# A change to a kernel

A Trainium2 kernel in raw Bass. Each change is traced through the code before it is run; then its result is given, and at the end why.

## The inputs

From the reference program:

~~~python
kernel_name = 'mk_decoder_postln_d1_seqx_r8_b4d205'
~~~

The reference program's inputs, by name, type and shape:

~~~text
x: float32 [32, 64, 128]
ctx_1024: float32 [32, 64, 128]
L0_attn_Wqkv: float32 [384, 128]
L0_attn_Wout: float32 [128, 128]
L0_xattn_Wq: float32 [128, 128]
L0_xattn_bq: float32 [128]
L0_xattn_Wk: float32 [128, 128]
L0_xattn_bk: float32 [128]
L0_xattn_Wv: float32 [128, 128]
L0_xattn_bv: float32 [128]
L0_xattn_Wo: float32 [128, 128]
L0_xattn_bo: float32 [128]
L0_ffn_Wr: float32 [128, 8]
L0_ffn_W1: float32 [8, 128, 512]
L0_ffn_b1: float32 [8, 512]
L0_ffn_W2: float32 [8, 512, 128]
L0_ffn_b2: float32 [8, 128]
~~~

## The kernel

This version passes the check below. Parts that the changes do not touch are left out, as marked.

~~~python
from contextlib import ExitStack
import concourse.bass as bass
from concourse import mybir
import numpy as np
F32 = mybir.dt.float32
ALU = mybir.AluOpType
ACT = mybir.ActivationFunctionType
AX = mybir.AxisListType
P = 128
BATCH, SEQ, D = 32, 64, 128
PAIRS = BATCH // 2
HEADS, DH = 16, 8
SCALE = 1.0 / float(np.sqrt(DH))
SOFTMAX_EPS = 1e-6
CLIP_FLOOR = float(np.exp(-50.0))
LN_EPS = 1e-5
E = 8
FF = 512
FJ = FF // P
# ... lines 20 to 22 left out
ESLOT = PAIRS * PSLOT
DSLOT = E * PSLOT
BSLOT = E * CAP
A, B = 0, 1
def need(eng, sem, count):
    if isinstance(count, int) and count <= 0:
        return
    eng.wait_ge(sem, count)
def capped(n):
    return min(n, PAIRS) if isinstance(n, int) else n
def peeled(eng, count, body, first=1):
    for m in range(first):
        body(m)
    with eng.Fori(first, count) as m:
        body(m)
# ... lines 38 to 45 stand in the diff
        run(i)
    for i in range(PAIRS, PAIRS + 3):
        run(i)
def decoder_kernel(nc, t_in, out):
    with ExitStack() as ctx:
        def sb(name, shape):
            return ctx.enter_context(nc.sbuf_tensor(name, shape, F32))
        def sem(name):
            return ctx.enter_context(nc.semaphore(name))
        def sem2(name):
            return [sem(name + "_self"), sem(name + "_cross")]
        xT = sb("xT", [P, PAIRS * P])
        cT = sb("cT", [P, PAIRS * P])
        xnat = sb("xnat", [P, PAIRS, D])
        x1b_all = sb("x1b_all", [P, PAIRS, D])
        x2_all = sb("x2_all", [P, PAIRS, D])
        logits = sb("logits", [P, PAIRS, E])
        ident = sb("ident", [P, P])
        hmask = sb("hmask", [P, 4, SEQ])
        before = sb("before", [P, P])
        rank = sb("rank", [P, E])
        slotno = sb("slotno", [P, PSLOT])
# ... lines 68 to 75 stand in the diff
        bv_cols = sb("bv_cols", [P, P])
        bo_all = sb("bo_all", [P, D])
        wr = sb("wr", [P, E])
        b1 = sb("b1", [P, E, FJ])
        b2 = sb("b2", [P, E])
        mhalf = sb("mhalf", [P, 1])
        xs = [sb(f"xs{n}", [P, 2, 2, SEQ]) for n in (A, B)]
# ... lines 83 to 96 stand in the diff
        VE = [sb(f"VE{n}", [P, 1]) for n in (A, B)]
        RS = [sb(f"RS{n}", [P, 1]) for n in (A, B)]
        XN = [sb(f"XN{n}", [P, D]) for n in (A, B)]
        x2T = sb("x2T", [P, P])
        rmax = sb("rmax", [P, PAIRS])
# ... lines 102 to 110 left out
        x2s = [sb(f"x2s{n}", [P, D]) for n in range(2)]
# ... lines 112 to 114 left out
        w2 = [sb(f"w2_{n}", [P, FJ, D]) for n in range(2)]
        HT = [sb(f"HT{n}", [P, FJ, ESLOT]) for n in range(2)]
        yg_in = [sb(f"yg_in{n}", [P, 4, BSLOT]) for n in range(2)]
        yg = [sb(f"yg{n}", [P, 4, P]) for n in range(2)]
        res = [sb(f"res{n}", [P, D]) for n in range(2)]
        bank = [ctx.enter_context(nc.psum_tensor(f"bank{n}", [P, 512], F32)) for n in range(8)]
        S_bank = [bank[0], bank[1]]
        PT_bank = [bank[2], bank[3]]
        QV_bank = bank[4]
        K_bank = bank[5]
        O_bank = bank[6]
# ... lines 126 to 140 stand in the diff
        ye_done = [sem("ye_done0"), sem("ye_done1")]
        h_done, h_ready_act, h_ready_dve = sem("h_done"), sem("h_ready_act"), sem("h_ready_dve")
        y_ready = [sem("yexp_ready0"), sem("yexp_ready1")]
        x2s_ready = [sem("x2s_ready0"), sem("x2s_ready1")]
        d_done = [sem("d_done0"), sem("d_done1")]
        buf_ready = [sem("buf_ready0"), sem("buf_ready1")]
        ygin_ready = [sem("ygin_ready0"), sem("ygin_ready1")]
        ygt_done = [sem("ygt_done0"), sem("ygt_done1")]
        yg_ready = [sem("yg_ready0"), sem("yg_ready1")]
        c_done = [sem("c_done0"), sem("c_done1")]
        fr_ready, fst, fmv = [sem("fr0"), sem("fr1")], [sem("fst0"), sem("fst1")], [sem("fmv0"), sem("fmv1")]
        fve, frs, res_ready = [sem("fve0"), sem("fve1")], [sem("frs0"), sem("frs1")], [sem("res0"), sem("res1")]
        router, rz_ready, rexp_ready = sem("router"), sem("rz_ready"), sem("rexp_ready")
        chosen_ready, pos_done, disp_ready, gdisp_ready = sem("chosen_ready"), sem("pos_done"), sem("disp_ready"), sem("gdisp_ready")
# ... lines 155 to 161 stand in the diff
            def load(dst, name, s, view=None):
                src = t_in[name] if view is None else view
                sp.dma_start(dst, src).then_inc(s, 16)
                return 1
            half = PAIRS * P // 8
            n = load(xT[:, 0:half], "xT", first_in, t_in["xT"][:, 0:half])
            n += load(wq[A][:], "wq_self", first_in) + load(wk[A][:], "wk_self", first_in)
# ... lines 169 to 179 stand in the diff
            def weights(e, k):
                sp.dma_start(w1[k][:], t_in["w1"][bass.ds(e, 1)].rearrange("o c f -> c (o f)")).then_inc(w_in[k], 16)
                sp.dma_start(w2[k][:], t_in["w2"][bass.ds(e, 1)].rearrange("o (j p) c -> p (o j) c", p=P)).then_inc(w_in[k], 16)
            weights(0, 0)
            weights(1, 1)
# ... lines 185 to 188 left out
            with sp.Fori(0, PAIRS // 2) as m:
                for k in range(2):
                    sp.wait_ge(res_ready[k], m + 1)
                    sp.dma_start(out[bass.ds(2 * m + k, 1)].rearrange("o t c -> t (o c)"), res[k][:]).then_inc(out_done, 16)
            sp.wait_ge(out_done, 16 * PAIRS)
        @block.gpsimd
        def _(pool):
            for n in (A, B):
                nc.gpsimd.memset(QZ[n][:], 0.0)
                nc.gpsimd.memset(VB[n][:], 0.0)
# ... lines 199 to 210 stand in the diff
                need(pool, k_done[n], u)
                src = xt_view[n][:, bass.ds(u, 1)].rearrange("p o b k -> p (o b) k")
                nc.gpsimd.tensor_copy(xs[n][:], src.unsqueeze(2).broadcast_to([P, 2, 2, SEQ])).then_inc(xs_ready[n], 1)
# ... lines 214 to 235 stand in the diff
                nc.gpsimd.tensor_copy(x2s[k][:], x2_all[:, bass.ds(p, 1)].rearrange("p o c -> p (o c)"))\
                    .then_inc(x2s_ready[k], 1)
            for k in range(2):
                copy_x2(k, k)
            with pool.Fori(1, PAIRS // 2) as m:
# ... lines 241 to 248 left out
            def copy_yg(p, k):
                d = yg_in[k][:].rearrange("p n (e s) -> p n e s", s=CAP)
                for b in range(2):
                    nc.gpsimd.tensor_copy(d[:, b], yv[:, bass.ds(p, 1), b].rearrange("p o e s -> p (o e) s"))
                    last = nc.gpsimd.tensor_copy(d[:, 2 + b], gv[:, bass.ds(p, 1), b].rearrange("p o e s -> p (o e) s"))
                last.then_inc(ygin_ready[k], 1)
# ... lines 255 to 267 left out
        def _(act):
            def spread_queries(n, u):
                need(act, qv_done[n], u + 1)
                need(act, s_done[n], 2 * u)
                for g in range(4):
                    r = slice(32 * g, 32 * g + 32)
                    src = QV_bank[r, 0:P].rearrange("p (b q) -> p b q", b=2)
                    if n == A:
                        last = nc.scalar.activation(QZ[n][r, :, g], src, ACT.Copy)
                    else:
                        last = nc.scalar.activation(QZ[n][r, :, g], src, ACT.Identity, bias=bias[r, 0:1])
# ... lines 279 to 289 stand in the diff
                nc.scalar.activation(PZ[n][:, b], PZ[n][:, b], ACT.Exp, scale=SCALE).then_inc(p_ready[n], 1)
            def turned_probs(n, u, b):
                need(act, t_done[n], 2 * u + b + 1)
# ... lines 293 to 303 stand in the diff
                    need(act, qv_done[B], u)
                    nc.scalar.activation(x1T[:].rearrange("p b q -> p (b q)"), Y_bank[:, P:2 * P], ACT.Copy)\
                        .then_inc(xt_ready[n], 1)
                else:
                    need(act, lg_done, u)
                    nc.scalar.activation(x2T[:], Y_bank[:, P:2 * P], ACT.Copy).then_inc(xt_ready[n], 1)
            def keep_logits(u):
                need(act, lg_done, u + 1)
                nc.scalar.activation(logits[:, bass.ds(u, 1)].rearrange("p o e -> p (o e)"), Y_bank[:, 2 * P:2 * P + E],
# ... lines 313 to 343 stand in the diff
            bufv = buf[:].rearrange("p e (u s) -> p u e s", s=PSLOT)
            with act.Fori(0, PAIRS // 2) as m:
                act.wait_ge(d_done[0], m + 1)
                nc.scalar.activation(bufv[:, bass.ds(2 * m, 1)].rearrange("p o e s -> p (o e) s"),
                                     bank[0][:, 0:DSLOT].rearrange("p (e s) -> p e s", s=PSLOT), ACT.Copy).then_inc(buf_ready[0], 1)
            def hidden(e, k, j, m):
                act.wait_ge(h_done, FJ * e + j + 1)
                if not isinstance(m, int) or m > 0:
                    act.wait_ge(ye_done[k], m)
                nc.scalar.activation(HT[k][:, j], bank[j][:, 0:ESLOT], ACT.Relu,
                                     bias=b1[:, bass.ds(e, 1), j]).then_inc(h_ready_act, 1)
            def experts(m):
                for k in range(2):
# ... lines 357 to 362 left out
                    nc.scalar.activation(yexp[:, bass.ds(2 * m, 1)].rearrange("p o s -> p (o s)"), bank[4][:, 0:ESLOT],
                                         ACT.Identity, bias=b2[:, bass.ds(2 * m, 1)]).then_inc(y_ready[0], 1)
# ... lines 365 to 367 left out
            def keep_turned(m):
                for k in range(2):
                    act.wait_ge(ygt_done[k], m + 1)
                    need(act, c_done[k], m)
                    nc.scalar.activation(yg[k][0:BSLOT].rearrange("p n c -> p (n c)"), bank[k][0:BSLOT, :], ACT.Copy)\
                        .then_inc(yg_ready[k], 1)
            peeled(act, PAIRS // 2, keep_turned)
        @block.tensor
        def _(pe):
# ... lines 377 to 405 stand in the diff
                need(pe, km_ready[n], u + 1)
                need(pe, z_ready[n], 2 * u + b)
                for gp in range(2):
                    last = mm(S_bank[n][:, 256 * gp:256 * gp + 256], QZ[n][:, b, 2 * gp:2 * gp + 2], KM[n][:, b],
# ... lines 410 to 416 stand in the diff
                last.then_inc(t_done[n], 1)
# ... lines 418 to 525 stand in the diff
            pe.wait_ge(bo_ready, 1)
            pipeline(pe, iteration)
            pe.wait_ge(chosen_ready, 1)
            mm(bank[6][:, 0:PAIRS * E], before[:], chosen[:].rearrange("p u e -> p (u e)"), start=True, stop=True)\
                .then_inc(pos_done, 1)
            pe.wait_ge(disp_ready, 1)
            def dispatch(m):
                for k in range(2):
                    need(pe, x2s_ready[k], m + 1)
                    need(pe, buf_ready[k], m)
                    mm(bank[k][:, 0:DSLOT], x2s[k][:], disp[:, bass.ds(2 * m + k, 1)].rearrange("p o e s -> p (o e s)"),
# ... lines 537 to 547 left out
            def down(e, k, m):
# ... lines 549 to 552 left out
                for j in range(FJ):
                    last = mm(bank[4 + k][:, 0:ESLOT], w2[k][:, j], HT[k][:, j], start=(j == 0), stop=(j == FJ - 1))
                last.then_inc(ye_done[k], 1)
# ... lines 556 to 567 left out
            def turn_pair(k, m):
# ... lines 569 to 571 left out
                for n in range(4):
                    last = nc.tensor.transpose(bank[k][0:BSLOT, P * n:P * n + P], yg_in[k][:, n], ident[:])
                last.then_inc(ygt_done[k], 1)
            def combine(k, m):
                pe.wait_ge(yg_ready[k], m + 1)
                need(pe, fr_ready[k], m)
                for b in range(2):
                    last = mm(bank[6 + k][:, 0:D], yg[k][0:BSLOT, 2 + b], yg[k][0:BSLOT, b], start=(b == 0), stop=(b == 1))
                last.then_inc(c_done[k], 1)
# ... lines 581 to 592 left out
        def _(dve):
            V = nc.vector
            def mask_keys(n, u):
                need(dve, k_done[n], u + 1)
                need(dve, s_done[n], 2 * u)
                src = K_bank[:, 0:P].rearrange("p (b k) -> p b k", b=2)
                if n == A:
                    V.tensor_tensor(KM[n][:], src.unsqueeze(2).broadcast_to([P, 2, 4, SEQ]), headed(hmask[:], 2), ALU.mult)\
                        .then_inc(km_ready[n], 1)
                else:
                    for b in range(2):
                        last = V.scalar_tensor_tensor(KM[n][:, b], headed(src[:, b], 4), bias[:, 1:2], hmask[:],
                                                      ALU.add, ALU.mult)
                    last.then_inc(km_ready[n], 1)
            def row_max(n, u, b):
                need(dve, s_done[n], 2 * u + b + 1)
                V.tensor_reduce(MX[n][:, b], S_bank[n][:].rearrange("p (h k) -> p h k", k=SEQ), AX.X, ALU.max)\
                    .then_inc(mx_ready[n], 1)
            def less_max(n, u, b):
                need(dve, mx_ready[n], 2 * u + b + 1)
# ... lines 613 to 639 stand in the diff
                    x = xnat[:, bass.ds(u, 1)]
                else:
                    need(dve, x1b_ready, u + 1)
                    x = x1b_all[:, bass.ds(u, 1)]
                V.tensor_tensor(R[n][:], Y_bank[:, 0:D], x.rearrange("p o c -> p (o c)"), ALU.add).then_inc(r_ready[n], 1)
                need(dve, r_ready[n], u + 1)
                V.bn_stats(ST[n][:], R[n][:]).then_inc(st_ready[n], 1)
                dve.wait_ge(rest_in, 16 * REST)
                need(dve, st_ready[n], u + 1)
                V.bn_aggr(MV[n][:], ST[n][:]).then_inc(mv_ready[n], 1)
                need(dve, mv_ready[n], u + 1)
                V.tensor_scalar(VE[n][:], MV[n][:, 1:2], LN_EPS, None, ALU.add).then_inc(ve_ready[n], 1)
            def layer_norm(n, u):
                need(dve, rs_ready[n], u + 1)
                need(dve, xt_done[n], u)
                need(dve, x1b_ready if n == A else x2_kept, u)
                V.tensor_scalar(XN[n][:], R[n][:], MV[n][:, 0:1], RS[n][:], ALU.subtract, ALU.mult)\
                    .then_inc(xn_ready[n], 1)
# ... lines 658 to 696 stand in the diff
                count[0] += 1
                ins.then_inc(router, 1)
                dve.wait_ge(router, count[0])
            wide = lambda t: t[:].unsqueeze(2).broadcast_to([P, PAIRS, E])
            dve.wait_ge(lg_ready, PAIRS)
            then(V.tensor_reduce(rmax[:], logits[:], AX.X, ALU.max))
            V.tensor_tensor(rz[:], logits[:], wide(rmax), ALU.subtract).then_inc(rz_ready, 1)
            dve.wait_ge(rexp_ready, 1)
            then(V.tensor_reduce(rmax[:], prob[:], AX.X, ALU.add))
            then(V.reciprocal(rmax[:], rmax[:]))
            then(V.tensor_tensor(prob[:], prob[:], wide(rmax), ALU.mult))
            left = prob
            for k in range(TOPK):
                then(V.tensor_reduce(rmax[:], left[:], AX.X, ALU.max))
# ... lines 711 to 718 left out
            V.tensor_tensor(chosen[:], pick[0][:], pick[1][:], ALU.add).then_inc(chosen_ready, 1)
# ... lines 720 to 724 left out
            V.tensor_tensor(disp[:].rearrange("p u e s -> p (u e) s"), headed(slotno[:], PAIRS * E),
                            flat(place).unsqueeze(2).broadcast_to([P, PAIRS * E, PSLOT]), ALU.is_equal).then_inc(disp_ready, 1)
# ... lines 727 to 732 left out
            V.tensor_tensor(gdisp[:].rearrange("p u e s -> p (u e) s"), disp[:].rearrange("p u e s -> p (u e) s"),
                            flat(gate).unsqueeze(2).broadcast_to([P, PAIRS * E, PSLOT]), ALU.mult).then_inc(gdisp_ready, 1)
# ... lines 735 to 745 left out
            def odd_result(m):
                dve.wait_ge(ye_done[1], m + 1)
                V.tensor_scalar(yexp[:, bass.ds(2 * m + 1, 1)].rearrange("p o s -> p (o s)"), bank[5][:, 0:ESLOT],
                                b2[:, bass.ds(2 * m + 1, 1)], None, ALU.add).then_inc(y_ready[1], 1)
# ... lines 750 to 753 left out
            def sum_stats(k, m):
                dve.wait_ge(c_done[k], m + 1)
                need(dve, res_ready[k], m)
                V.tensor_tensor(R[k][:], bank[6 + k][:, 0:D], x2_all[:, bass.ds(2 * m + k, 1)].rearrange("p o c -> p (o c)"),
                                ALU.add).then_inc(fr_ready[k], 1)
                dve.wait_ge(fr_ready[k], m + 1)
                V.bn_stats(ST[k][:], R[k][:]).then_inc(fst[k], 1)
                dve.wait_ge(rest_in, 16 * REST)
                dve.wait_ge(fst[k], m + 1)
                V.bn_aggr(MV[k][:], ST[k][:]).then_inc(fmv[k], 1)
                dve.wait_ge(fmv[k], m + 1)
                V.tensor_scalar(VE[k][:], MV[k][:, 1:2], LN_EPS, None, ALU.add).then_inc(fve[k], 1)
            def finish(m):
                for k in range(2):
                    sum_stats(k, m)
                for k in range(2):
                    dve.wait_ge(frs[k], m + 1)
                    need(dve, out_done, 32 * m)
                    V.tensor_scalar(res[k][:], R[k][:], MV[k][:, 0:1], RS[k][:], ALU.subtract, ALU.mult)\
                        .then_inc(res_ready[k], 1)
            peeled(dve, PAIRS // 2, finish)
FIRST = 6
REST = 17
def kernel(x, ctx_1024, L0_attn_Wqkv, L0_attn_Wout, L0_xattn_Wq, L0_xattn_bq, L0_xattn_Wk, L0_xattn_bk, L0_xattn_Wv,
           L0_xattn_bv, L0_xattn_Wo, L0_xattn_bo, L0_ffn_Wr, L0_ffn_W1, L0_ffn_b1, L0_ffn_W2, L0_ffn_b2):
# ... lines 779 to 787 stand in the diff
    tok, batch = row % SEQ, row // SEQ
    hh = (row // DH) % 4
    f = np.float32
    slot = np.where(batch[:, None, None] == np.arange(2)[None, :, None], np.arange(CAP)[None, None, :], -2)
    arrays = {
        "xT": c(x.reshape(PAIRS * P, D).T),
# ... lines 794 to 803 stand in the diff
        "w1": c(np.asarray(L0_ffn_W1)), "w2": c(np.asarray(L0_ffn_W2)),
        "b1": c(np.asarray(L0_ffn_b1).reshape(E, FJ, P).transpose(2, 0, 1)),
# ... lines 806 to 811 stand in the diff
    }
    nc = bacc.Bacc("TRN2", target_bir_lowering=False, num_devices=1)
    t_in = {k: nc.dram_tensor(f"in_{k}", v.shape, F32, kind="ExternalInput").ap() for k, v in arrays.items()}
    out = nc.dram_tensor("out", (PAIRS, P, D), F32, kind="ExternalOutput").ap()
    decoder_kernel(nc, t_in, out)
    r = run_bass_kernel_spmd(nc, [{f"in_{k}": v for k, v in arrays.items()}], core_ids=[0])
    return r.results[0]["out"].reshape(BATCH, SEQ, D)
~~~

## The check

Each version is built for the chip and then run in the instruction-level simulator with its race detector on. The run must end, and the outputs must be finite and agree with the reference within bounds. A version can fail by a data race, a semaphore race, a deadlock, NaN or inf, wrong values, a read of memory that it has not written, or a refusal by the build. The simulator fills memory that was never written with NaN and refuses most reads of bytes that still belong to an earlier tile.

## Change 1, to the kernel above

~~~diff
--- before.py
+++ after.py
@@ -38,8 +38,7 @@
 def pipeline(eng, iteration):
     def run(i):
         live = lambda u: not isinstance(u, int) or 0 <= u < PAIRS
-        units = (i, i - 2, i - 1, i - 3)
-        iteration(*[u if live(u) else None for u in units])
+        iteration(*[u if live(u) else None for u in (i, i - 1, i - 2, i - 3)])
     for i in range(4):
         run(i)
     with eng.Fori(4, PAIRS) as i:
@@ -68,8 +67,8 @@
         wq = [sb("wq_self", [P, D]), sb("wq_cross", [P, D])]
         wk = [sb("wk_self", [P, D]), sb("wk_cross", [P, D])]
         wv = [sb("wv_self", [P, D]), sb("wv_cross", [P, D])]
-        wo = [sb("wo_self", [P, 2, D]), sb("wo_cross", [P, 2, D])]
-        wo_full = sb("wo_full", [P, D])
+        wo = [sb("wo_self", [P, D]), sb("wo_cross", [P, D])]
+        ones_sel = sb("ones_sel", [P, 2, 32])
         bias = sb("bias", [P, 4])
         bo_row = sb("bo_row", [1, D])
         ones_row = sb("ones_row", [1, P])
@@ -83,14 +82,13 @@
         x1T = sb("x1T", [P, 2, SEQ])
         QZ = [sb(f"QZ{n}", [P, 2, 4, SEQ]) for n in (A, B)]
         KM = [sb(f"KM{n}", [P, 2, 4, SEQ]) for n in (A, B)]
-        VB = [sb(f"VB{n}", [P, 2, 2, 2, 2, 18]) for n in (A, B)]
+        VB = [sb(f"VB{n}", [P, 8, 96]) for n in (A, B)]
         MX = [sb(f"MX{n}", [P, 2, 8]) for n in (A, B)]
         PZ = [sb(f"PZ{n}", [P, 2, 8, SEQ]) for n in (A, B)]
         PT = [sb(f"PT{n}", [P, 2, 4, P]) for n in (A, B)]
-        DEN = [sb(f"DEN{n}", [P, 8, 2]) for n in (A, B)]
-        REC = [sb(f"REC{n}", [P, 8, 2]) for n in (A, B)]
-        ON = [sb(f"ON{n}", [P, 8, 2, 8]) for n in (A, B)]
-        OT = [sb(f"OT{n}", [P, 2, SEQ]) for n in (A, B)]
+        DEN = sb("DEN", [P, P])
+        REC = [sb(f"REC{n}", [P, P]) for n in (A, B)]
+        ON = [sb(f"ON{n}", [P, P]) for n in (A, B)]
         R = [sb(f"R{n}", [P, D]) for n in (A, B)]
         ST = [sb(f"ST{n}", [P, 6]) for n in (A, B)]
         MV = [sb(f"MV{n}", [P, 2]) for n in (A, B)]
@@ -126,15 +124,15 @@
         Y_bank = bank[7]
         first_in, rest_in, out_done = sem("first_in"), sem("rest_in"), sem("out_done")
         w_in = [sem("w_in0"), sem("w_in1")]
-        zero_ready, ones_ready, bv_ready = sem("zero_ready"), sem("ones_ready"), sem("bv_ready")
+        zero_ready, bv_ready = sem("zero_ready"), sem("bv_ready")
         bo_sum, bo_ready = sem("bo_sum"), sem("bo_ready")
         xs_ready = sem2("xs_ready")
         qv_done, k_done = sem2("qv_done"), sem2("k_done")
         qz_ready, vb_ready, km_ready = sem2("qz_ready"), sem2("vb_ready"), sem2("km_ready")
         s_done, mx_ready, z_ready, p_ready = sem2("s_done"), sem2("mx_ready"), sem2("z_ready"), sem2("p_ready")
+        clip_ready = sem("clip_ready")
         t_done, pt_ready, pv_done = sem2("t_done"), sem2("pt_ready"), sem2("pv_done")
-        den_ready, rec_ready, on_ready = sem2("den_ready"), sem2("rec_ready"), sem2("on_ready")
-        ot_done, ot_ready, y_done = sem2("ot_done"), sem2("ot_ready"), sem2("y_done")
+        den_ready, rec_ready, on_ready, y_done = sem("den_ready"), sem2("rec_ready"), sem2("on_ready"), sem2("y_done")
         r_ready, st_ready, mv_ready, ve_ready = sem2("r_ready"), sem2("st_ready"), sem2("mv_ready"), sem2("ve_ready")
         rs_ready, xn_ready, xt_done, xt_ready = sem2("rs_ready"), sem2("xn_ready"), sem2("xt_done"), sem2("xt_ready")
         x1b_ready, x2_kept, lg_done, lg_ready = sem("x1b_ready"), sem("x2_kept"), sem("lg_done"), sem("lg_ready")
@@ -155,7 +153,6 @@
         def headed(ap, n):
             return ap.unsqueeze(1).broadcast_to([ap.shape[0], n, *ap.shape[1:]])
         xt_view = [t[:, :].rearrange("p (u b k) -> p u b k", b=2, k=SEQ) for t in (xT, cT)]
-        O_view = O_bank[:, 0:288].rearrange("p (n g h d) -> p n g h d", n=8, g=2, h=2)
         block = ctx.enter_context(nc.Block())
         @block.sync
         def _(sp):
@@ -169,11 +166,11 @@
             n += load(wv[A][:], "wv_self", first_in) + load(hmask[:], "hmask", first_in)
             n += load(ident[:], "ident", first_in)
             assert n == FIRST
-            n = load(wo[A][:], "wo_self", rest_in) + load(xnat[:], "xnat", rest_in)
+            n = load(wo[A][:], "wo_self", rest_in) + load(ones_sel[:], "ones_sel", rest_in) + load(xnat[:], "xnat", rest_in)
             n += load(xT[:, half:], "xT", rest_in, t_in["xT"][:, half:])
             n += load(cT[:], "cT", rest_in)
             for dst, name in ((wq[B], "wq_cross"), (wk[B], "wk_cross"), (wv[B], "wv_cross"), (wo[B], "wo_cross"),
-                              (wo_full, "wo_full"), (bias, "bias"), (bo_row, "bo_row"), (wr, "wr"), (b1, "b1"),
+                              (bias, "bias"), (bo_row, "bo_row"), (wr, "wr"), (b1, "b1"),
                               (b2, "b2"), (before, "before"), (rank, "rank"), (slotno, "slotno")):
                 n += load(dst[:], name, rest_in)
             assert n == REST
@@ -199,12 +196,6 @@
             nc.gpsimd.memset(mhalf[:], -0.5)
             nc.gpsimd.memset(ones_row[:], 1.0).then_inc(zero_ready, 1)
             pool.wait_ge(zero_ready, 1)
-            for hl in range(2):
-                for n in (A, B):
-                    ones = VB[n][:].rearrange("p b g l h (e j) -> p (b g l h) e j", e=2)
-                    last = nc.gpsimd.memset(ones[64 * hl:64 * hl + 64, :, hl, DH:DH + 1], 1.0)
-                last.then_inc(ones_ready, 1)
-                pool.wait_ge(ones_ready, hl + 1)
             pool.wait_ge(rest_in, 16 * REST)
             nc.gpsimd.tensor_copy(bv_cols[:], bias[:, 2:3].broadcast_to([P, P])).then_inc(bv_ready, 1)
             def stage(n, u):
@@ -214,22 +205,37 @@
             def power(n, u):
                 need(pool, ve_ready[n], u + 1)
                 nc.gpsimd.tensor_tensor(RS[n][:], VE[n][:], mhalf[:], ALU.pow).then_inc(rs_ready[n], 1)
-            def iteration(ha, hb, ta, tb):
-                if ha is not None:
-                    stage(A, ha)
-                if hb is not None:
-                    stage(B, hb)
-                if ta is not None:
-                    power(A, ta)
-                    need(pool, bo_ready, 1) if isinstance(ta, int) else None
-                    need(pool, xn_ready[A], ta + 1)
-                    nc.gpsimd.tensor_tensor(x1b_all[:, bass.ds(ta, 1)].rearrange("p o c -> p (o c)"), XN[A][:],
-                                            bo_all[:], ALU.add).then_inc(x1b_ready, 1)
-                if tb is not None:
-                    power(B, tb)
-                    need(pool, xn_ready[B], tb + 1)
-                    nc.gpsimd.tensor_copy(x2_all[:, bass.ds(tb, 1)].rearrange("p o c -> p (o c)"), XN[B][:])\
-                        .then_inc(x2_kept, 1)
+            def clip(u, b):
+                count = 2 * u + b + 1 if isinstance(u, int) else pool.snap(2 * u + b + 1)
+                pool.wait_ge(zero_ready, 1)
+                need(pool, p_ready[A], count)
+                half = PZ[A][:, b].rearrange("p h k -> p (h k)")
+                nc.gpsimd.tensor_scalar(half, half, CLIP_FLOOR, None, ALU.max).then_inc(clip_ready, 1)
+            def keep_x1(u):
+                need(pool, xn_ready[A], u + 1)
+                if isinstance(u, int):
+                    pool.wait_ge(bo_ready, 1)
+                nc.gpsimd.tensor_tensor(x1b_all[:, bass.ds(u, 1)].rearrange("p o c -> p (o c)"), XN[A][:],
+                                        bo_all[:], ALU.add).then_inc(x1b_ready, 1)
+            def keep_x2(u):
+                need(pool, xn_ready[B], u + 1)
+                nc.gpsimd.tensor_copy(x2_all[:, bass.ds(u, 1)].rearrange("p o c -> p (o c)"), XN[B][:])\
+                    .then_inc(x2_kept, 1)
+            def iteration(u0, u1, u2, u3):
+                if u2 is not None:
+                    stage(B, u2)
+                    power(A, u2)
+                if u0 is not None:
+                    stage(A, u0)
+                if u1 is not None:
+                    clip(u1, 0)
+                if u2 is not None:
+                    keep_x1(u2)
+                if u1 is not None:
+                    clip(u1, 1)
+                if u3 is not None:
+                    power(B, u3)
+                    keep_x2(u3)
             pipeline(pool, iteration)
             pool.wait_ge(x2_kept, PAIRS)
             def copy_x2(p, k):
@@ -279,11 +285,11 @@
                 last.then_inc(qz_ready[n], 1)
             def spread_values(n, u):
                 need(act, pv_done[n], 2 * u)
-                src = QV_bank[:, P:3 * P].rearrange("p (m h d) -> p m h d", h=2, d=DH)
-                dst = VB[n][:].rearrange("p b g l h (e j) -> p (b g l h) e j", e=2)
+                src = QV_bank[:, P:3 * P].rearrange("p (m g h d) -> p m g h d", g=2, h=2, d=DH)
+                dst = VB[n][:].rearrange("p m (h j) -> p m h j", h=2)
                 for hl in range(2):
                     r = slice(64 * hl, 64 * hl + 64)
-                    last = nc.scalar.activation(dst[r, :, hl, 0:DH], src[r, :, hl], ACT.Copy)
+                    last = nc.scalar.activation(dst[r, :, :, DH * hl:DH * hl + DH], src[r, :, :, hl], ACT.Copy)
                 last.then_inc(vb_ready[n], 1)
             def exponentials(n, u, b):
                 need(act, z_ready[n], 2 * u + b + 1)
@@ -293,11 +299,6 @@
                 need(act, pv_done[n], 2 * u + b - 1)
                 nc.scalar.activation(PT[n][:, b].rearrange("p m q -> p (m q)"), PT_bank[n][:], ACT.Copy)\
                     .then_inc(pt_ready[n], 1)
-            def turned_heads(n, u):
-                need(act, ot_done[n], u + 1)
-                need(act, y_done[n], u)
-                nc.scalar.activation(OT[n][:].rearrange("p g q -> p (g q)"), K_bank[:, P:2 * P], ACT.Copy)\
-                    .then_inc(ot_ready[n], 1)
             def turned_x(n, u):
                 need(act, xt_done[n], u + 1)
                 if n == A:
@@ -313,31 +314,33 @@
                                      ACT.Copy).then_inc(lg_ready, 1)
             act.wait_ge(first_in, 16 * FIRST)
             act.wait_ge(zero_ready, 1)
-            act.wait_ge(ones_ready, 2)
-            def iteration(ha, hb, ta, tb):
-                if ha is not None:
-                    spread_queries(A, ha)
-                    spread_values(A, ha)
-                if hb is not None:
-                    if isinstance(hb, int) and hb == 0:
+            def iteration(u0, u1, u2, u3):
+                if u1 is not None:
+                    exponentials(A, u1, 0)
+                    exponentials(A, u1, 1)
+                if u2 is not None:
+                    turned_x(A, u2)
+                    if isinstance(u2, int) and u2 == 0:
                         act.wait_ge(rest_in, 16 * REST)
-                    spread_queries(B, hb)
-                    spread_values(B, hb)
-                if ta is not None:
-                    turned_heads(A, ta)
-                if tb is not None:
-                    turned_heads(B, tb)
-                for b in range(2):
-                    if ha is not None:
-                        exponentials(A, ha, b)
-                    if hb is not None:
-                        exponentials(B, hb, b)
-                        turned_probs(B, hb, b)
-                if ta is not None:
-                    turned_x(A, ta)
-                if tb is not None:
-                    turned_x(B, tb)
-                    keep_logits(tb)
+                    spread_queries(B, u2)
+                    spread_values(B, u2)
+                if u1 is not None:
+                    turned_probs(A, u1, 0)
+                if u2 is not None:
+                    exponentials(B, u2, 0)
+                if u1 is not None:
+                    turned_probs(A, u1, 1)
+                if u2 is not None:
+                    exponentials(B, u2, 1)
+                if u0 is not None:
+                    spread_queries(A, u0)
+                    spread_values(A, u0)
+                if u2 is not None:
+                    turned_probs(B, u2, 0)
+                    turned_probs(B, u2, 1)
+                if u3 is not None:
+                    turned_x(B, u3)
+                    keep_logits(u3)
             pipeline(act, iteration)
             act.wait_ge(rz_ready, 1)
             nc.scalar.activation(prob[:], rz[:], ACT.Exp).then_inc(rexp_ready, 1)
@@ -377,29 +380,17 @@
             mm = nc.tensor.matmul
             def project(n, u):
                 need(pe, xs_ready[n], u + 1)
-                if n == A:
-                    need(pe, vb_ready[A], u)
-                    need(pe, vb_ready[B], u - 2)
-                    q_src = xs[A][:, :, 0]
-                else:
-                    need(pe, vb_ready[A], capped(u + 3))
-                    need(pe, vb_ready[B], u)
+                def bank_read(ready):
+                    need(pe, ready[A], u if n == A else capped(u + 2))
+                    need(pe, ready[B], u - 1 if n == A else u)
+                if n == B:
                     need(pe, xt_ready[A], u + 1)
-                    q_src = x1T[:]
-                mm(QV_bank[:, 0:P], wq[n][:], q_src, start=True, stop=True)
+                bank_read(vb_ready)
+                mm(QV_bank[:, 0:P], wq[n][:], xs[A][:, :, 0] if n == A else x1T[:], start=True, stop=True)
                 for b in range(2):
                     last = mm(QV_bank[:, P * (b + 1):P * (b + 2)], xs[n][:, b], wv[n][:], start=True, stop=True)
                 last.then_inc(qv_done[n], 1)
-                if n == A:
-                    need(pe, km_ready[A], u)
-                    need(pe, km_ready[B], u - 2)
-                    need(pe, ot_ready[A], u - 1)
-                    need(pe, ot_ready[B], u - 3)
-                else:
-                    need(pe, km_ready[A], capped(u + 3))
-                    need(pe, km_ready[B], u)
-                    need(pe, ot_ready[A], u + 1)
-                    need(pe, ot_ready[B], u - 1)
+                bank_read(km_ready)
                 mm(K_bank[:, 0:P], wk[n][:], xs[n][:, :, 0], start=True, stop=True).then_inc(k_done[n], 1)
             def scores(n, u, b):
                 need(pe, qz_ready[n], u + 1)
@@ -410,7 +401,7 @@
                               start=True, stop=True)
                 last.then_inc(s_done[n], 1)
             def turn_probs(n, u, b):
-                need(pe, p_ready[n], 2 * u + b + 1)
+                need(pe, clip_ready if n == A else p_ready[B], 2 * u + b + 1)
                 need(pe, pt_ready[n], 2 * u + b)
                 for m in range(4):
                     last = nc.tensor.transpose(PT_bank[n][:, P * m:P * m + P], PZ[n][:, b, 2 * m:2 * m + 2].rearrange("p h k -> p (h k)"), ident[:])
@@ -418,108 +409,74 @@
             def weigh_values(n, u, b):
                 need(pe, pt_ready[n], 2 * u + b + 1)
                 need(pe, vb_ready[n], u + 1)
-                if n == A:
-                    need(pe, on_ready[A], u)
-                    need(pe, on_ready[B], u - 2)
-                else:
-                    need(pe, on_ready[A], capped(u + 3))
-                    need(pe, on_ready[B], u)
-                for gp in range(2):
+                need(pe, on_ready[A], u if n == A else capped(u + 2))
+                need(pe, on_ready[B], u - 1 if n == A else u)
+                for col, sums in ((0, False), (P, True)):
                     for hp in range(2):
-                        c = 36 * (4 * b + 2 * gp + hp)
-                        last = mm(O_bank[:, c:c + 36], PT[n][:, b, 2 * gp + hp], VB[n][:, b, gp, :, hp],
-                                  start=True, stop=True)
+                        for g in range(4):
+                            w = ones_sel[:, hp] if sums else VB[n][:, 4 * b + g, 32 * hp:32 * hp + 32]
+                            q = SEQ * (g % 2)
+                            last = mm(O_bank[32 * g:32 * g + 32, col + SEQ * b:col + SEQ * b + SEQ], w,
+                                      PT[n][:, b, 2 * (g // 2) + hp, q:q + SEQ], start=(hp == 0), stop=(hp == 1))
                 last.then_inc(pv_done[n], 1)
-            def turn_heads(n, u):
+            def project_out(n, u):
                 need(pe, on_ready[n], u + 1)
                 if n == A:
-                    need(pe, km_ready[A], capped(u + 2))
-                    need(pe, km_ready[B], u)
-                    need(pe, ot_ready[A], u)
-                    need(pe, ot_ready[B], u - 2)
-                else:
-                    need(pe, km_ready[A], capped(u + 4))
-                    need(pe, km_ready[B], capped(u + 2))
-                    need(pe, ot_ready[A], capped(u + 3))
-                    need(pe, ot_ready[B], u)
-                nc.tensor.transpose(K_bank[:, P:2 * P], ON[n][:].rearrange("p m h d -> p (m h d)"), ident[:])\
-                    .then_inc(ot_done[n], 1)
-            def project_out(n, u):
-                pe.wait_ge(rest_in, 16 * REST)
-                need(pe, ot_ready[n], u + 1)
-                if n == A:
-                    need(pe, lg_ready, u - 2)
+                    need(pe, lg_ready, u - 1)
                     need(pe, xt_ready[A], u)
                 else:
-                    need(pe, r_ready[A], capped(u + 3))
                     need(pe, xt_ready[A], capped(u + 2))
                     need(pe, lg_ready, u)
-                for b in range(2):
-                    r = slice(64 * b, 64 * b + 64)
-                    for g in range(2):
-                        last = mm(Y_bank[r, 0:D], OT[n][r, g], wo[n][r, g], start=(g == 0), stop=(g == 1))
-                last.then_inc(y_done[n], 1)
+                mm(Y_bank[:, 0:D], ON[n][:], wo[n][:], start=True, stop=True).then_inc(y_done[n], 1)
             def turn_x(n, u):
                 need(pe, xn_ready[n], u + 1)
-                if n == A:
-                    need(pe, r_ready[B], u - 1)
-                    need(pe, lg_ready, u - 2)
-                else:
-                    need(pe, xt_ready[A], capped(u + 3))
                 nc.tensor.transpose(Y_bank[:, P:2 * P], XN[n][:], ident[:]).then_inc(xt_done[n], 1)
             def route(u):
                 need(pe, xt_ready[B], u + 1)
                 mm(Y_bank[:, 2 * P:2 * P + E], x2T[:], wr[:], start=True, stop=True).then_inc(lg_done, 1)
             pe.wait_ge(first_in, 16 * FIRST)
-            def iteration(ha, hb, ta, tb):
-                if ha is not None:
-                    project(A, ha)
-                if hb is not None:
-                    project(B, hb)
-                if ha is not None:
-                    scores(A, ha, 0)
-                if ta is not None:
-                    if isinstance(ta, int) and ta == 0:
-                        pe.wait_ge(rest_in, 16 * REST)
-                    turn_heads(A, ta)
-                if hb is not None:
-                    scores(B, hb, 0)
-                if tb is not None:
-                    turn_heads(B, tb)
-                if ha is not None:
-                    scores(A, ha, 1)
-                if ta is not None:
-                    project_out(A, ta)
-                if ha is not None:
-                    turn_probs(A, ha, 0)
-                if hb is not None:
-                    scores(B, hb, 1)
-                if tb is not None:
-                    project_out(B, tb)
-                if hb is not None:
-                    turn_probs(B, hb, 0)
-                if ha is not None:
-                    weigh_values(A, ha, 0)
-                    turn_probs(A, ha, 1)
-                if ta is not None:
-                    turn_x(A, ta)
-                if hb is not None:
-                    turn_probs(B, hb, 1)
-                if ha is not None:
-                    weigh_values(A, ha, 1)
-                if tb is not None:
-                    turn_x(B, tb)
-                if hb is not None:
-                    weigh_values(B, hb, 0)
-                if tb is not None:
-                    route(tb)
-                if hb is not None:
-                    weigh_values(B, hb, 1)
+            def iteration(u0, u1, u2, u3):
+                if u1 is not None:
+                    scores(A, u1, 0)
+                if u2 is not None:
+                    project_out(A, u2)
+                if u3 is not None:
+                    weigh_values(B, u3, 0)
+                if u1 is not None:
+                    scores(A, u1, 1)
+                if u3 is not None:
+                    weigh_values(B, u3, 1)
+                if u2 is not None:
+                    turn_x(A, u2)
+                    project(B, u2)
+                if u1 is not None:
+                    turn_probs(A, u1, 0)
+                if u2 is not None:
+                    scores(B, u2, 0)
+                if u1 is not None:
+                    turn_probs(A, u1, 1)
+                    weigh_values(A, u1, 0)
+                if u3 is not None:
+                    project_out(B, u3)
+                if u2 is not None:
+                    scores(B, u2, 1)
+                if u1 is not None:
+                    weigh_values(A, u1, 1)
+                if u0 is not None:
+                    project(A, u0)
+                if u3 is not None:
+                    turn_x(B, u3)
+                if u2 is not None:
+                    turn_probs(B, u2, 0)
+                if u3 is not None:
+                    route(u3)
+                if u2 is not None:
+                    turn_probs(B, u2, 1)
             def bias_out():
                 pe.wait_ge(rest_in, 16 * REST)
                 pe.wait_ge(bv_ready, 1)
                 pe.wait_ge(zero_ready, 1)
-                mm(Y_bank[:, 3 * P:4 * P], bv_cols[:], wo_full[:], start=True, stop=False)
+                mm(Y_bank[:, 3 * P:4 * P], bv_cols[:], wo[B][:], start=True, stop=False)
                 mm(Y_bank[:, 3 * P:4 * P], ones_row[:], bo_row[:], start=False, stop=True).then_inc(bo_sum, 1)
             pe.wait_ge(zero_ready, 1)
             bias_out()
@@ -613,27 +570,17 @@
                 need(dve, t_done[n], 2 * u + b - 1)
                 V.tensor_tensor(PZ[n][:, b], S_bank[n][:].rearrange("p (h k) -> p h k", k=SEQ),
                                 MX[n][:, b].unsqueeze(2).broadcast_to([P, 8, SEQ]), ALU.subtract).then_inc(z_ready[n], 1)
-            def turned_probs(n, u, b):
-                need(dve, t_done[n], 2 * u + b + 1)
-                need(dve, pv_done[n], 2 * u + b - 1)
-                V.tensor_scalar(PT[n][:, b].rearrange("p m q -> p (m q)"), PT_bank[n][:], CLIP_FLOOR, None, ALU.max)\
-                    .then_inc(pt_ready[n], 1)
             def normalise(n, u):
                 need(dve, pv_done[n], 2 * u + 2)
-                need(dve, ot_done[n], u)
-                for g in range(2):
-                    r = slice(64 * g, 64 * g + 64)
-                    den = O_view[r, :, g, :, DH]
-                    last = V.tensor_scalar(DEN[n][r], den, SOFTMAX_EPS if n == A else 0.0, None, ALU.add)
-                last.then_inc(den_ready[n], 1)
-                need(dve, den_ready[n], u + 1)
-                V.reciprocal(REC[n][:], DEN[n][:]).then_inc(rec_ready[n], 1)
+                den = O_bank[:, P:2 * P]
+                if n == A:
+                    V.tensor_scalar(DEN[:], den, SOFTMAX_EPS, None, ALU.add).then_inc(den_ready, 1)
+                    need(dve, den_ready, u + 1)
+                    den = DEN[:]
+                V.reciprocal(REC[n][:], den).then_inc(rec_ready[n], 1)
                 need(dve, rec_ready[n], u + 1)
-                for g in range(2):
-                    r = slice(64 * g, 64 * g + 64)
-                    last = V.tensor_tensor(ON[n][r], O_view[r, :, g, :, 0:DH],
-                                           REC[n][r].unsqueeze(3).broadcast_to([64, 8, 2, DH]), ALU.mult)
-                last.then_inc(on_ready[n], 1)
+                need(dve, y_done[n], u)
+                V.tensor_tensor(ON[n][:], O_bank[:, 0:P], REC[n][:], ALU.mult).then_inc(on_ready[n], 1)
             def residual(n, u):
                 need(dve, y_done[n], u + 1)
                 if n == A:
@@ -658,39 +605,34 @@
             dve.wait_ge(first_in, 16 * FIRST)
             dve.wait_ge(bo_sum, 1)
             V.tensor_copy(bo_all[:], Y_bank[:, 3 * P:4 * P]).then_inc(bo_ready, 1)
-            def iteration(ha, hb, ta, tb):
-                if ha is not None:
-                    mask_keys(A, ha)
-                if hb is not None:
-                    mask_keys(B, hb)
-                if ha is not None:
-                    row_max(A, ha, 0)
-                    less_max(A, ha, 0)
-                if hb is not None:
-                    row_max(B, hb, 0)
-                    less_max(B, hb, 0)
-                if ha is not None:
-                    row_max(A, ha, 1)
-                    less_max(A, ha, 1)
-                if ta is not None:
-                    residual(A, ta)
-                if ha is not None:
-                    turned_probs(A, ha, 0)
-                if hb is not None:
-                    row_max(B, hb, 1)
-                    less_max(B, hb, 1)
-                if ta is not None:
-                    layer_norm(A, ta)
-                if tb is not None:
-                    residual(B, tb)
-                if ha is not None:
-                    turned_probs(A, ha, 1)
-                if tb is not None:
-                    layer_norm(B, tb)
-                if ha is not None:
-                    normalise(A, ha)
-                if hb is not None:
-                    normalise(B, hb)
+            def iteration(u0, u1, u2, u3):
+                if u1 is not None:
+                    row_max(A, u1, 0)
+                    less_max(A, u1, 0)
+                if u2 is not None:
+                    residual(A, u2)
+                if u1 is not None:
+                    row_max(A, u1, 1)
+                    less_max(A, u1, 1)
+                if u2 is not None:
+                    layer_norm(A, u2)
+                if u3 is not None:
+                    normalise(B, u3)
+                if u2 is not None:
+                    mask_keys(B, u2)
+                    row_max(B, u2, 0)
+                    less_max(B, u2, 0)
+                if u3 is not None:
+                    residual(B, u3)
+                if u2 is not None:
+                    row_max(B, u2, 1)
+                    less_max(B, u2, 1)
+                if u3 is not None:
+                    layer_norm(B, u3)
+                if u1 is not None:
+                    normalise(A, u1)
+                if u0 is not None:
+                    mask_keys(A, u0)
             pipeline(dve, iteration)
             count = [0]
             def then(ins):
@@ -779,9 +721,6 @@
     import concourse.bacc as bacc
     from concourse.bass_utils import run_bass_kernel_spmd
     c = np.ascontiguousarray
-    def by_group(w):
-        t = np.asarray(w).T.reshape(2, 2, 32, D).transpose(0, 2, 1, 3).reshape(64, 2, D)
-        return c(np.concatenate([t, t], axis=0))
     x, ctx_1024 = np.asarray(x), np.asarray(ctx_1024)
     wqkv = np.asarray(L0_attn_Wqkv).T
     row = np.arange(P)
@@ -794,10 +733,9 @@
         "cT": c(ctx_1024.reshape(PAIRS * P, D).T),
         "xnat": c(x.reshape(PAIRS, P, D).transpose(1, 0, 2)),
         "wq_self": c(wqkv[:, 0:D]), "wk_self": c(wqkv[:, D:2 * D]), "wv_self": c(wqkv[:, 2 * D:3 * D]),
-        "wo_self": by_group(L0_attn_Wout),
+        "wo_self": c(np.asarray(L0_attn_Wout).T),
         "wq_cross": c(np.asarray(L0_xattn_Wq).T), "wk_cross": c(np.asarray(L0_xattn_Wk).T),
-        "wv_cross": c(np.asarray(L0_xattn_Wv).T), "wo_cross": by_group(L0_xattn_Wo),
-        "wo_full": c(np.asarray(L0_xattn_Wo).T),
+        "wv_cross": c(np.asarray(L0_xattn_Wv).T), "wo_cross": c(np.asarray(L0_xattn_Wo).T),
         "bias": c(np.stack([np.asarray(b) for b in (L0_xattn_bq, L0_xattn_bk, L0_xattn_bv, L0_xattn_bo)], axis=1)),
         "bo_row": c(np.asarray(L0_xattn_bo)[None, :]),
         "wr": c(np.asarray(L0_ffn_Wr)),
@@ -806,6 +744,8 @@
         "b2": c(np.asarray(L0_ffn_b2).T),
         "ident": np.eye(P, dtype=f),
         "hmask": c(np.broadcast_to((hh[:, None, None] == np.arange(4)[None, :, None]), (P, 4, SEQ)).astype(f)),
+        "ones_sel": c(np.broadcast_to((np.arange(4)[None, None, :, None] == 2 * np.arange(2)[None, :, None, None]
+                                       + batch[:, None, None, None]), (P, 2, 4, DH)).reshape(P, 2, 32).astype(f)),
         "before": ((tok[:, None] < tok[None, :]) & (batch[:, None] == batch[None, :])).astype(f),
         "rank": c(np.broadcast_to(E - np.arange(E), (P, E)).astype(f)),
         "slotno": c(slot.reshape(P, PSLOT).astype(f)),
~~~

### Trace

1. Hunks, in order.
   - `pipeline`: the units become (i, i-1, i-2, i-3).
   - SBUF: `wo` is [P,D], `wo_full` becomes `ones_sel`, `VB` is [P,8,96], `DEN` is single, `REC` and `ON` are [P,P], `OT` goes.
   - Semaphores: `ones_ready` and the `ot_*` go, `clip_ready` is new, `den_ready` is single.
   - sync: new load list.
   - Pool: the memset of ones goes; new `clip`, `keep_x1`, `keep_x2` and order.
   - ACT: `spread_values` layout, `turned_heads` removed, new order.
   - PE: bank waits, column-tiled `weigh_values`, `turn_heads` removed, single `project_out`, new order.
   - DVE: `turned_probs` removed, `normalise` rewritten, new order.
   - Host: new arrays.

2. Loads. `rest_in` gets `wo[A]`, `ones_sel`, `xnat` (3), the rest of xT and cT (5), then wq, wk, wv, wo, bias, bo_row, wr, b1, b2, before, rank and slotno (17). That equals `REST = 17`. PE reads `ones_sel` and `wo` only after `bias_out`, which waits for `16 * REST` ahead of the pipeline. The removed wait in `project_out` is covered by that one. `residual(A, 0)` reads `xnat` after `y_done`, which PE raises after the same wait.

3. Space: wo -1024 B, wo_full -512, ones_sel +256, VB +3840, DEN +384, REC +896, ON 0, OT -1024: a net +2816 B per partition. BSLOT = 8·CAP must fit 128 partitions, so CAP is at most 16. The printed large buffers then stay well below 208 KiB, although some declarations are left out.

4. Does the value layout match the weights slice? QV column 128b+32g+16gg+8h+d is read as `(m g h d)`, with m = 4b+g. Rows 64hl take h = hl and land at column 48gg+8hl+d of `VB`. The slice `32*hp:32*hp+32` sees, for hp=0, offset 0 on rows 0-63 and offset 8 on rows 64-127. For hp=1 it sees 48-32=16 and 56-32=24. Head 2hp+hl therefore sits at offset 8(2hp+hl), and all other bytes are zero from the memset. ACT waits `zero_ready` before its writes.

5. Does `PT` agree? S rows are (g%2, q) and S columns are (g//2, hh, k). Transpose m covers slots 2m and 2m+1, so m = 2(g//2)+hp with partition (hl,k). The operand `PT[n][:, b, 2 * (g // 2) + hp, q:q + SEQ]` is exactly that block. The output has rows 32g+8hh+d and column 64b+q, so `ON` is feature by token. `mm(Y_bank[:, 0:D], ON[n][:], wo[n][:])` with wo = W.T gives token by D. `ones_sel` is 1 where hh == 2hp + row//64, which matches the sum for each head. `bias_out` uses `wo[B]`, now the full transpose.

6. Can a start flag destroy a partial sum? The Trainium skill's PSUM page says a first matmul clears the bits of the bank on the quadrants it writes, not data. Quadrant g sees col 0 hp 0, col 0 hp 1, then col P hp 0, hp 1. Each group closes before the next starts in its quadrant, and other g are other quadrants. Sums of b=0 survive b=1 as data. Output starts 0/32/64/96 with M=32 are legal column tiles according to the TensorE page, and one row tile (K=128) is used throughout.

7. O_bank reuse. In iteration i the order is B(i-3), then A(i-1). A with u=i-1 needs `on_ready[A]` u and `on_ready[B]` u-1 = i-2, which is after `normalise(B, i-3)`. B with u=i-3 needs `on_ready[A]` u+2 = i-1, after `normalise(A, i-2)`. First trips: i=1 needs 0, and i=3 needs A 2 and B 1. Tail, i=18: B u=15, capped(17)=16. All exact, so DVE reads and PE writes do not overlap.

8. QV and K banks. Project A (u=i) needs [A] i and [B] i-1, where B(i-2) ran earlier in the iteration. Project B (u=i-2) needs [A] u+2=i, which is A(i-1) from the previous iteration, and [B] u. At i=17 the cap gives 16. `vb_ready` comes after both spreads on ACT, a strict FIFO. Each bank's last reader is covered.

9. Y_bank, order A-out, A-turn, B-out, B-turn, route. `project_out(A, i-2)` waits `lg_ready` i-3, which is route(i-4)'s reader. `turn_x(A)` waits `xn_ready[A]`, which follows the residual read. `project_out(B, i-3)` waits `xt_ready[A]` u+2 = i-1, the read of turn A(i-2), and `lg_ready` u. `turn_x(B)` waits `xn_ready[B]`, and route waits `xt_ready[B]`. With the new units, the orders that the waits dropped from `turn_x` gave are implied by these. The bo_all read precedes every DVE item that leads to the first `on_ready`.

10. In-place PZ[A]: DVE writes, ACT exponentiates, Pool clips after `p_ready[A]` 2u+b+1, and PE transposes after `clip_ready` 2u+b+1. The next `less_max` waits `t_done` 2u+b-1, the transpose of (u-1,b). Clipping before rather than after the transpose gives the same numbers. The Pool operand is SBUF only. `PT` rewrite waits `pv_done` 2u+b-1; `PT_bank` rewrite waits `pt_ready` 2u+b.

11. `normalise`: DEN to reciprocal is closed by `den_ready` u+1, and the next DEN write by the `rec_ready` wait. REC is rewritten after `pv_done` 2u+2, whose matmuls waited for `on_ready` u. ON waits `y_done[n]` u. The multiply has one PSUM input, and all 128 rows of sums are written, positive.

12. Deadlock, middle trip i=5 (A1=4, A2=3, B3=2). PE scores A(4,0) uses QZ and KM of trip 4. A-out(3) uses on_ready of trip 4, and B weigh(2) uses pt_ready from the end of trip 4. DVE does max, residual A(3), max 1. Pool's power(A,3) sits before the clips. LN A(3) gives turn_x A, ACT turned_x after two exponentials, then project B(3). `clip(4,0)` needs only ACT's first exponential; `keep_x1` needs LN A, which has its power already. DVE normalise B(2) precedes mask_keys B(3), and its pv_done is issued before project B.

13. Continuing: ACT turned A0 then waits for exp B0, whose scores precede PE's turn A1. Is `weigh(A,4,0)` stuck? It needs pt A0 and on_ready[B] 3, both already produced. Then B-out(2) feeds residual B, scores B1, exp B1. ACT `spread_queries(A,5)` needs project A(5), after weigh A1, whose pt came earlier from ACT. Project A(5) needs km_ready[B] 4, from DVE mask B(3), which is earlier. Pool power(B,2) follows clip 1. DVE ends with normalise A(4), mask A(5). No cycle appears. In trips 0-3 missing units only remove waits, and trips 16-18 use capped counts.

14. Other buffers: KM and QZ rewrites wait `s_done` 2u, VB waits `pv_done` 2u, xs waits `k_done` u, x1T waits `qv_done[B]` u, and x2T waits `lg_done` u. XN waits `xt_done` plus `x1b_ready` or `x2_kept`. `pool.snap(2 * u + b + 1)` is a plain count. Each semaphore keeps a single incrementing engine.

15. Weighing: no fault was found. The riskiest new access is the column-tiled O_bank accumulation next to DVE's reads, closed by `need(pe, on_ready[A], u if n == A else capped(u + 2))`, the `on_ready[B]` wait after it and the per-quadrant zero region. The remaining doubt is an unseen builder rule on the interleaved quadrant groups. The forecast is that the version passes.

Verdict before the run: it passes the check (chance of passing: 87 in 100).

### Result

The version deadlocked.

~~~text
DeadlockException: Deadlock detected!
simulate(): machine quiescent with 11 timeline(s) still parked — deadlock:
  Core 0: ACT waits for PE, PE waits for ACT.
  The program has branches, so an instruction said to be still to come may never run.
  Core 0: ACT is stuck at I-494 (EventSemaphore, just before kernel.py:300): t_done_cross (Sem131) is 3 and must be >= 4. PE I-1102 (Matmult, kernel.py:407) would add 1, but comes 5 instructions after I-1096, where PE is stuck; 6 more instructions would add to it.
  Core 0: PE is stuck at I-1096 (Matmult, kernel.py:436): xt_ready_cross (Sem158) is 0 and must be >= 1. ACT I-497 (Activation, kernel.py:310) would add 1, but comes 2 instructions after I-494, where ACT is stuck; 4 more instructions would add to it.
  Core 0: SP is stuck at I-2432 (FusedRegOps, just before kernel.py:178): ye_done0 (Sem163) is 0 and must be >= 1. PE I-1634 (Matmult, kernel.py:511) would add 1, but comes 398 instructions after I-1096, where PE is stuck; 2 more instructions would add to it.
  Core 0: DVE is stuck at I-1958 (TensorReduce, kernel.py:566): s_done_self (Sem121) is 6 and must be >= 7. PE I-1116 (Matmult, kernel.py:400) would add 1, but comes 12 instructions after I-1096, where PE is stuck; 3 more instructions would add to it.
  Core 0: PL is stuck at I-201
~~~

## Trying a fix

ACT's line gives `t_done_cross` 3 of 4, the wait of `turned_probs(B, 1, 1)`; PE's gives `xt_ready_cross` 0 of 1, the wait of `route(0)`. Both belong to trip i=3, with u2=1 and u3=0. The new PE order puts `route(u3)` before `turn_probs(B, u2, 1)`. The new ACT order puts `turned_probs(B, u2, 1)` before `turned_x(B, u3)`. PE therefore waits for the copy into `x2T`, while ACT first waits for a transpose that PE has queued behind `route`. Steps 12 and 13 stop before these calls. DVE's line is downstream of this; Pool's line is cut. A repair can give both queues one order for these calls. Reordering ACT would also do, but it splits `turned_x` from `keep_logits`; moving `route` last on PE touches one place. Walking the other printed calls shows no second crossing.

~~~diff
--- before.py
+++ after.py
@@ -469,8 +469,8 @@
                 if u2 is not None:
                     turn_probs(B, u2, 0)
+                if u2 is not None:
+                    turn_probs(B, u2, 1)
                 if u3 is not None:
                     route(u3)
-                if u2 is not None:
-                    turn_probs(B, u2, 1)
             def bias_out():
                 pe.wait_ge(rest_in, 16 * REST)
~~~

`turn_probs(B, u2, 1)` needs only `exponentials(B, u2, 1)` and `turned_probs(B, u2, 0)`, both ahead of ACT's blocked wait. ACT then reaches `turned_x(B, u3)`, which releases `route` and `keep_logits`. Counts and space stay the same, and the next `project_out(A, u2)` still waits for `lg_ready`. The remaining risk is a fault hidden so far, chiefly wrong values from the column-tiled `O_bank` sums, since the run stopped before outputs were compared; steps 5 and 6 support those sums. Chance of passing: 88 in 100.

The patched version passed the check.

The run confirms that the one move ends the deadlock and that the sums, never compared before, agree; the patched version was not run on a chip. It cures the fault and keeps the rest of the change, giving up only the place of `route(u3)` between the two B transposes. "it splits `turned_x` from `keep_logits`" is false: ACT can run both, in that order, between its two B copies.

## Why change 1 failed

The rule comes from the code: two in-order queues lock when each engine's wait stands ahead of the increment the other needs. The Trainium skill's page on hangs names unsatisfiable waits as a cause of hangs, so a chip would hang too (not run). The first kernel also had `turned_x(B, tb)` late on ACT, but its PE issued `turn_probs(B, hb, 1)` before `route(tb)`.

The trace in hindsight. Step 13 went wrong. Its walk of trip 5 never placed `route(u3)` between the two B transposes against ACT's final order, yet it stated "No cycle appears". Step 9 had noted "route waits `xt_ready[B]`" but used it only to order accesses to `Y_bank`, without asking what ACT must pass before raising it.

The claim that in trips 0-3 missing units only remove waits skipped trip 3, where all four units exist and the cycle first closes. The space sum of step 3 and the counts of steps 7 and 8 hold, and the patched version keeps them.

To carry over. When a change reorders the stages of a software pipeline on several engines, write every engine's full trip down to its last instruction, for the partial trips as well as the first trip in which all stages are live, and check for each wait that its producer is not queued behind a wait that, directly or through further engines, needs an instruction queued after the first wait.
